# A change to a kernel

A Trainium2 kernel in Tile. Each change is traced through the code before it is run; then its result is given, and at the end why.

## The inputs

From the reference program:

~~~python
kernel_name = 'mk_adj_seq_d1_adj_256_870abe'
def setup_inputs(seed: int = 0):
    np.random.seed(seed)
    _w = jnp.asarray
    def _rec_inputs():
        import jax
        import jax.numpy as jnp
        _gk = jax.random.key(seed)
        x = -9.806e-05 + 1 * jax.random.normal(jax.random.fold_in(_gk, 1), (16, 1024, 256), jnp.float32)
        _a = jax.random.bernoulli(jax.random.fold_in(_gk, 2), 0.00390625, (1024, 1024))
        _a = jnp.logical_or(_a, jnp.swapaxes(_a, -1, -2))
        _a = jnp.logical_or(_a, jnp.eye(1024, dtype=bool))
        _af = _a.astype(jnp.float32)
        _af = _af * jax.random.uniform(jax.random.fold_in(_gk, 3), (1024, 1024), jnp.float32, 0.05, 0.189921)
        adj = _af
        return x, adj
    x, adj = _rec_inputs()
    def _L0_gnn_setup():
        import jax, jax.numpy as jnp
        import numpy as np
        B, C, D = (16, 128, 256)
        key = jax.random.key(seed)
        ks = jax.random.split(key, 12)
        s = 0.05
        return {'h_t': jax.random.normal(ks[0], (B, C, D), jnp.float32), 'A_a': jax.random.normal(ks[1], (C, C), jnp.float32) * s, 'A_m': jax.random.normal(ks[2], (C, C), jnp.float32) * s, 'W1': jax.random.normal(ks[3], (2 * D, D), jnp.float32) * s, 'b1': jax.random.normal(ks[4], (D,), jnp.float32) * s, 'W2': jax.random.normal(ks[5], (D, 1), jnp.float32) * s, 'b2': jax.random.normal(ks[6], (1,), jnp.float32) * s, 'Wa': jax.random.normal(ks[7], (D, D), jnp.float32) * s, 'ba': jax.random.normal(ks[8], (D,), jnp.float32) * s, 'Wm': jax.random.normal(ks[9], (D, D), jnp.float32) * s, 'bm': jax.random.normal(ks[10], (D,), jnp.float32) * s, 'beta1': jnp.float32(1.0), 'beta2': jnp.float32(1.0), 'beta3': jnp.float32(1.0)}
    _L0_gnn_all = _L0_gnn_setup()
    _L0_gnn_in = {k: v for k, v in _L0_gnn_all.items() if k in ('W1', 'b1', 'W2', 'b2', 'Wa', 'ba', 'Wm', 'bm', 'beta1', 'beta2', 'beta3', )}
    del _L0_gnn_all
    return {
        "x": x,
        "adj": adj,
        "L0_gnn_W1": _L0_gnn_in["W1"],
        "L0_gnn_b1": _L0_gnn_in["b1"],
        "L0_gnn_W2": _L0_gnn_in["W2"],
        "L0_gnn_b2": _L0_gnn_in["b2"],
        "L0_gnn_Wa": _L0_gnn_in["Wa"],
        "L0_gnn_ba": _L0_gnn_in["ba"],
        "L0_gnn_Wm": _L0_gnn_in["Wm"],
        "L0_gnn_bm": _L0_gnn_in["bm"],
        "L0_gnn_beta1": _L0_gnn_in["beta1"],
        "L0_gnn_beta2": _L0_gnn_in["beta2"],
        "L0_gnn_beta3": _L0_gnn_in["beta3"],
    }
~~~

## The kernel

This version passes the check below.

~~~python
from contextlib import ExitStack
import concourse.bass as bass
import concourse.tile as tile
from concourse import bass_isa, mybir
from concourse._compat import with_exitstack
FP = mybir.dt.float32
FR = mybir.dt.float32r
I32 = mybir.dt.int32
AF = mybir.ActivationFunctionType
ALU = mybir.AluOpType
AX = mybir.AxisListType
P = 128
@with_exitstack
def kernel_body(
    ctx: ExitStack,
    tc: tile.TileContext,
    x: bass.AP,
    xT: bass.AP,
    adj: bass.AP,
    adjT: bass.AP,
    W1: bass.AP,
    b1: bass.AP,
    W2: bass.AP,
    b2: bass.AP,
    Wa: bass.AP,
    ba: bass.AP,
    Wm: bass.AP,
    bm: bass.AP,
    beta1: bass.AP,
    beta2: bass.AP,
    beta3: bass.AP,
    out: bass.AP,
):
    nc = tc.nc
    B, N, D = x.shape
    NT = N // P
    DC = D // P
    GB = 4
    NG = B // GB
    GD = GB * D
    W = 64
    NW = P // W
    TW = 5
    E = TW * P
    S = 24
    V = 32
    HALVES = [[0], [0], [0, 1], [1], [1]]
    OFF = [0, V, 2 * V, 4 * V, 5 * V, 6 * V]
    RC = 5 + S
    BIG = float(N * N)
    assert D == 256 and DC == 2 and NW == 2 and S % 8 == 0
    const = ctx.enter_context(tc.tile_pool(name="const", bufs=1))
    dram = ctx.enter_context(tc.tile_pool(name="dram", bufs=1, space=bass.MemoryType.DRAM))
    table = [dram.tile([N, 2 * GD], FP, name=f"table{g}") for g in range(NG)]
    adj_flat = adjT.rearrange("v (u one) -> (v u) one", one=1)
    x_rows = x.rearrange("b n d -> n b d")
    xT_rows = xT.rearrange("b (c p) n -> p (b c) n", p=P)
    def load_rows(src, n, name):
        t = const.tile([P, n], FP, name=name)
        nc.scalar.dma_start(t, bass.AP(tensor=src.tensor, offset=src.offset, ap=[[0, P], [1, n]]))
        return t
    def load_weights(src, name):
        t = const.tile([P, DC, D], FP, name=name)
        nc.scalar.dma_start(t, src.rearrange("(c p) k -> p c k", p=P))
        return t
    w_u = load_weights(W1[0:D], "w_u")
    w_v = load_weights(W1[D:2 * D], "w_v")
    b1_b = load_rows(b1, D, "b1_b")
    w2_b = load_rows(W2, D, "w2_b")
    b2_b = load_rows(b2, 1, "b2_b")
    def fixed(shape, name, dt=FP):
        return const.tile(shape, dt, name=name)
    ones = fixed([P, 2], "ones")
    nc.vector.memset(ones[:, 0:1], 1.0)
    nc.vector.memset(ones[:, 1:2], -1.0)
    ukey = fixed([P, N], "ukey")
    nc.vector.tensor_tensor_scan(ukey, ones[:, 0:1].to_broadcast([P, N]), ones[:, 1:2].to_broadcast([P, N]),
                                 float(N + 1), ALU.mult, ALU.add)
    upto = fixed([P, E], "upto")
    nc.vector.tensor_scalar(upto, ukey[:, :E], -1.0, float(N), ALU.mult, ALU.add)
    rows32 = fixed([P, 32], "rows32")
    nc.vector.transpose(rows32, upto[:, :32])
    row = rows32[:, 0:1]
    for q in range(1, P // 32):
        sl = slice(32 * q, 32 * q + 32)
        nc.vector.tensor_scalar(row[sl], row[sl], float(32 * q), None, ALU.add)
    late = fixed([P, 1], "late")
    nc.vector.tensor_scalar(late, row, float(W), None, ALU.is_ge)
    soon = fixed([P, 1], "soon")
    nc.vector.tensor_scalar(soon, row, float(W), None, ALU.is_lt)
    inw = fixed([P, 1], "inw")
    nc.vector.scalar_tensor_tensor(inw, late, -float(W), row, ALU.mult, ALU.add)
    upper = fixed([P, 1], "upper")
    nc.vector.tensor_scalar(upper, inw, float(V), None, ALU.is_ge)
    lower = fixed([P, 1], "lower")
    nc.vector.tensor_scalar(lower, inw, float(V), None, ALU.is_lt)
    MID = TW // 2
    until = fixed([P, 1], "until")
    nc.vector.tensor_scalar(until, upper, float((TW - 1 - MID) * P), float((MID + 1) * P), ALU.mult, ALU.add)
    since = fixed([P, 1], "since")
    nc.vector.tensor_scalar(since, upper, float(MID * P), None, ALU.mult)
    base = fixed([P, 1], "base")
    nc.vector.tensor_scalar(base, upper, float(E), None, ALU.mult)
    ahead = fixed([P, P], "ahead")
    below = fixed([P, P], "below")
    hv = fixed([P, 2 * NW, 1], "hv")
    for q in range(2 * NW):
        nc.vector.tensor_tensor(hv[:, q, :], late if q // 2 else soon, upper if q % 2 else lower, ALU.mult)
    nc.vector.memset(below, 0.0)
    for q in range(2 * NW):
        c = slice(q * V, (q + 1) * V)
        nc.vector.tensor_scalar(ahead[:, c], upto[:, c], row, hv[:, q, :], ALU.is_le if q % 2 else ALU.is_gt, ALU.mult)
        if q % 2:
            nc.vector.tensor_scalar(ahead[:, c], ahead[:, c], -1.0, None, ALU.mult)
            nc.vector.tensor_copy(below[:, c], hv[:, q - 1, :].to_broadcast([P, V]))
    slot_of = fixed([P, NW, TW], "slot_of")
    for w in range(NW):
        nc.vector.tensor_scalar(slot_of[:, w, :], upto[:, :TW], float(P), row, ALU.mult, ALU.add)
    swap = fixed([P, P], "swap", FR)
    for w in range(NW):
        nc.vector.tensor_scalar(swap[:, w * W:(w + 1) * W], upto[:, (1 - w) * W:(2 - w) * W], row, None, ALU.is_equal)
    ident = fixed([P, P], "ident")
    nc.vector.tensor_scalar(ident, upto[:, :P], row, None, ALU.is_equal)
    place = fixed([P, 2, V], "place")
    nc.vector.tensor_copy(place.rearrange("p k v -> p (k v)"), upto[:, :W])
    slot, nth = upto, upto[:, :S]
    unit = fixed([P, P], "unit", FR)
    nc.vector.tensor_scalar(unit, upto[:, :P], 0.0, None, ALU.is_ge)
    edge = fixed([P, 1], "edge")
    nc.vector.tensor_scalar(edge, inw, 0.0, None, ALU.is_equal)
    def spread(parts, v):
        nc.vector.tensor_copy(parts, v)
        nc.vector.tensor_tensor(parts[W:], v[W:], parts[W:].bitcast(FP), ALU.subtract)
        nc.vector.tensor_scalar(parts, parts.bitcast(FP), edge, None, ALU.mult)
    b1_p = fixed([P, D], "b1_p", FR)
    spread(b1_p, b1_b)
    bias_p = fixed([P, D], "bias_p", FR)
    uidx = const.tile([P, NT * NW, TW], I32, name="uidx")
    vidx = const.tile([P, NT * NW, TW], I32, name="vidx")
    val = const.tile([P, NT * NW, TW], FP, name="val")
    onehot = const.tile([P, NT * NW, OFF[TW]], mybir.dt.bfloat16, name="onehot")
    whose = const.tile([P, NT * NW, E], mybir.dt.uint8, name="whose")
    thr = const.tile([P, NT], FP, name="thr")
    rest = const.tile([P, NT], FP, name="rest")
    nc.gpsimd.memset(val, 0.0)
    turns = const.tile([P, NT + 1], I32, name="turns")
    main = ctx.enter_context(ExitStack())
    gat = main.enter_context(tc.tile_pool(name="gat", bufs=1))
    one = main.enter_context(tc.tile_pool(name="one", bufs=1))
    big = main.enter_context(tc.tile_pool(name="big", bufs=2))
    hts = main.enter_context(tc.tile_pool(name="hts", bufs=NT + 2))
    wk = main.enter_context(tc.tile_pool(name="wk", bufs=3))
    psc = main.enter_context(tc.tile_pool(name="psc", bufs=2, space=bass.MemoryType.PSUM))
    psa = main.enter_context(tc.tile_pool(name="psa", bufs=1, space=bass.MemoryType.PSUM))
    psm = main.enter_context(tc.tile_pool(name="psm", bufs=2, space=bass.MemoryType.PSUM))
    def small(name):
        return psm.tile([P, 512], FP, name="misc")
    def aside(vt):
        return psc.tile([P, GD], FP, name="pc") if vt < EARLY else small("pl")
    def lists(vt):
        key = big.tile([P, N], FP, name="key", bufs=2)
        nc.sync.dma_start(key, adjT[vt * P:(vt + 1) * P, :])
        yield
        R = wk.tile([P, RC], FP, name="R", bufs=2)
        top = R[:, 5:5 + S]
        count = wk.tile([P, 1], FP, name="count", bufs=2)
        unread = one.tile([P, N], mybir.dt.uint8, name="unread")
        nc.vector.scalar_tensor_tensor(key, key, 0.0, ukey, ALU.not_equal, ALU.mult)
        nc.scalar.activation(unread, key, AF.Sign, accum_out=count)
        for s in range(0, S, 8):
            yield
            nc.vector.max(top[:, s:s + 8], key)
            if s + 8 < S:
                nc.vector.scalar_tensor_tensor(key, key, top[:, s + 7:s + 8], key, ALU.is_lt, ALU.mult)
        used = wk.tile([P, S], FP, name="used", bufs=2)
        nc.vector.tensor_scalar(used, top, 0.0, None, ALU.is_gt, ALU.add, accum_out=R[:, 0:1])
        nc.vector.tensor_scalar(R[:, 2:3], row, float(N), float(vt * P * N), ALU.mult, ALU.add)
        nc.vector.memset(R[:, 3:4], 1.0)
        nc.vector.tensor_copy(R[:, 4:5], inw)
        yield
        pw = aside(vt)
        nc.tensor.matmul(pw[:, 0:1], ahead, R[:, 0:1], start=True, stop=True)
        nc.tensor.matmul(pw[:, 1:2], below, R[:, 0:1], start=True, stop=True)
        yield
        first = R[:, 1:2]
        nc.vector.tensor_tensor(first, pw[:, 0:1], base, ALU.add)
        from_ = wk.tile([P, 1], FP, name="from", bufs=2)
        nc.vector.tensor_tensor(from_, pw[:, 1:2], since, ALU.max)
        held = wk.tile([P, 1], FP, name="held", bufs=2)
        nc.vector.tensor_scalar(held, first, -1.0, until, ALU.mult, ALU.add)
        nc.vector.tensor_scalar(held, held, 0.0, R[:, 0:1], ALU.max, ALU.min)
        nc.vector.scalar_tensor_tensor(held, first, from_, held, ALU.is_ge, ALU.mult)
        nc.vector.tensor_tensor(R[:, 0:1], held, first, ALU.add)
        nc.vector.tensor_tensor(rest[:, vt:vt + 1], count, held, ALU.subtract)
        mark = big.tile([P, E], FP, name="made")
        nc.vector.tensor_scalar(mark, slot, R[:, 0:1], None, ALU.is_lt)
        none = wk.tile([P, 1], FP, name="none", bufs=2)
        nc.vector.tensor_scalar(none, held, 0.0, float(N + 1), ALU.is_equal, ALU.mult)
        nc.vector.tensor_scalar(held, held, -1.0, None, ALU.add)
        nc.vector.scalar_tensor_tensor(mark, slot, first, mark, ALU.is_ge, ALU.mult)
        last = wk.tile([P, 1], FP, name="last", bufs=2)
        nc.vector.scalar_tensor_tensor(used, nth, held, top, ALU.is_equal, ALU.mult, accum_out=last)
        nc.vector.tensor_tensor(thr[:, vt:vt + 1], last, none, ALU.add)
        yield
        RR = wk.tile([P, NW, RC], FP, name="RR", bufs=2)
        few = wk.tile([P, E], mybir.dt.uint8, name="few", bufs=2)
        nc.scalar.copy(few, mark)
        for w, mine in enumerate((soon, late)):
            nc.vector.tensor_scalar(RR[:, w, :], R, mine, None, ALU.mult)
            for h in range(2):
                nc.scalar.dma_start(whose[h * W:(h + 1) * W, vt * NW + w, :], few[w * W:(w + 1) * W])
        pe = aside(vt)
        for j in range(TW):
            nc.tensor.matmul(pe[:, j * NW * RC:(j + 1) * NW * RC], mark[:, j * P:(j + 1) * P],
                             RR.rearrange("p w r -> p (w r)"), start=True, stop=True)
        yield
        M = NW * TW
        L = wk.tile([P, M, RC], FP, name="L", bufs=2)
        nc.scalar.copy(L.rearrange("p (w j) r -> p w j r", w=NW),
                       pe[:, :M * RC].rearrange("p (j w r) -> p w j r", w=NW, r=RC))
        yield
        s_of = wk.tile([P, M], FP, name="s_of", bufs=2)
        nc.vector.tensor_tensor(s_of, slot_of.rearrange("p w j -> p (w j)"), L[:, :, 1], ALU.subtract)
        eq = wk.tile([P, M, S], FP, name="eq", bufs=1)
        nc.vector.tensor_tensor(eq, nth.unsqueeze(1).to_broadcast([P, M, S]),
                                s_of.unsqueeze(2).to_broadcast([P, M, S]), ALU.is_equal)
        nc.vector.tensor_tensor(eq, eq, L[:, :, 5:], ALU.mult)
        k_of = wk.tile([P, M], FP, name="k_of", bufs=2)
        nc.vector.tensor_reduce(k_of, eq, AX.X, ALU.add)
        sl = slice(vt * NW, (vt + 1) * NW)
        nc.vector.tensor_scalar(uidx[:, sl].rearrange("p w j -> p (w j)"), k_of, -1.0, float(N), ALU.mult, ALU.add)
        nc.vector.tensor_tensor(k_of, L[:, :, 2], k_of, ALU.subtract)
        nc.vector.scalar_tensor_tensor(k_of, L[:, :, 3], -BIG, k_of, ALU.mult, ALU.add)
        nc.vector.tensor_scalar(vidx[:, sl].rearrange("p w j -> p (w j)"), k_of, BIG + N, None, ALU.add)
        col = L.rearrange("p (w j) r -> p w j r", w=NW)
        for q in range(2):
            j = slice(q * MID, q * MID + MID + 1)
            nc.vector.tensor_tensor(
                onehot[:, sl, q * 3 * V:(q + 1) * 3 * V].rearrange("p w (j v) -> p w j v", j=3),
                place[:, q, :].unsqueeze(1).unsqueeze(1).to_broadcast([P, NW, 3, V]),
                col[:, :, j, 4:5].to_broadcast([P, NW, 3, V]), ALU.is_equal)
        wanted.extend((i, j) for i in range(vt * NW, (vt + 1) * NW) for j in range(TW))
    wanted = []
    def fetch_val(n):
        for i, j in wanted[:n]:
            nc.gpsimd.indirect_dma_start(
                out=val[:, i, j:j + 1], out_offset=None, in_=adj_flat,
                in_offset=bass.IndirectOffsetOnAxis(ap=vidx[:, i, j:j + 1], axis=0),
                bounds_check=N * N - 1, oob_is_err=False)
        del wanted[:n]
    longest = const.tile([P, NT], FP, name="longest")
    def count_rest():
        most = const.tile([P, 1], FP, name="most")
        nc.vector.tensor_reduce(most, longest, AX.X, ALU.max)
        nc.vector.tensor_copy(turns[:, :NT], longest)
        nc.vector.tensor_copy(turns[:, NT:], most)
    due = {}
    def after(step, f):
        due.setdefault(step, []).append(f)
    hTs = {}
    def load_hT(k):
        g, nt = divmod(k, NT)
        hTs[k] = hts.tile([P, GB, DC, P], FP, name="hT")
        nc.sync.dma_start(hTs[k].rearrange("p b c n -> p (b c) n"),
                          xT_rows[:, g * GB * DC:(g + 1) * GB * DC, nt * P:(nt + 1) * P])
    def copy_h(k):
        g, nt = divmod(k, NT)
        nc.scalar.dma_start(table[g][nt * P:(nt + 1) * P, GD:].rearrange("n (b d) -> n b d", b=GB),
                            x_rows[nt * P:(nt + 1) * P, g * GB:(g + 1) * GB, :])
    def half_product(p, hT, wt, h, begun):
        for bb in range(2):
            for i in range(DC):
                nc.tensor.matmul(p[:, bb * D:(bb + 1) * D], hT[:, 2 * h + bb, i, :], wt[:, i, :],
                                 start=(i == 0 and not begun), stop=(i == DC - 1), skip_group_check=begun)
    def add_row(p, parts):
        nc.tensor.matmul(p, unit, parts.unsqueeze(1).to_broadcast([P, 2, D]),
                         start=True, stop=False, skip_group_check=True)
    def rows(k):
        g, nt = divmod(k, NT)
        tab = big.tile([P, GD], FP, name="tab")
        for h in range(2):
            step = yield
            c = slice(2 * h * D, (2 * h + 2) * D)
            p = small("p")
            half_product(p, hTs[k], w_u, h, False)
            nc.scalar.copy(tab[:, c], p)
        after(step + 1, lambda: nc.sync.dma_start(table[g][nt * P:(nt + 1) * P, :GD], tab))
    cuts = {}
    def halves(k):
        X = cuts[k] = big.tile([P, NW, GD], FR, name="X")
        low = one.tile([P, GD], FR, name="low")
        for h in range(2):
            step = yield
            c = slice(2 * h * D, (2 * h + 2) * D)
            p = small("p")
            add_row(p, b1_p)
            half_product(p, hTs[k], w_v, h, True)
            nc.scalar.copy(X[:, 0, c], p)
            after(step + 1, lambda c=c, p=p: nc.vector.tensor_tensor(
                low[:, c], p, X[:, 0, c].bitcast(FP), ALU.subtract))
        yield
        nc.scalar.copy(X[W:, 1, :], X[W:, 0, :].bitcast(FP))
        for h in range(2):
            yield
            c = slice(2 * h * D, (2 * h + 2) * D)
            pl = small("pl")
            nc.tensor.matmul(pl, swap, low[:, c], start=True, stop=True)
            for w in range(NW):
                s = slice((1 - w) * W, (2 - w) * W)
                nc.scalar.copy(X[s, w, c], pl[s])
    NF = 5
    fetched = []
    for i in range(NF):
        t = gat.tile([P, 2 * GD], FP, name=f"fetched{i}")
        nc.gpsimd.memset(t, 0.0)
        fetched.append(t)
    def chain(*gens):
        for gen in gens:
            yield from gen
    EARLY = 3
    engines = mybir.EngineType
    main.enter_context(tc.manual_schedule(
        engines={engines.PE, engines.DVE, engines.Activation, engines.Pool, engines.SP}))
    def do(step):
        for f in due.pop(step, ()):
            f()
    def go(gen, step):
        try:
            gen.send(step)
        except StopIteration:
            pass
    pair = [lists(0), lists(1)]
    next(pair[0])
    load_hT(0)
    next(pair[1])
    load_hT(1)
    made, at = 2, 0
    OP = 2 * NT
    piece = parts = None
    for m in range(OP):
        step = m - OP - 10
        k, h = divmod(m, 2)
        if h == 0:
            if k + 2 < NT:
                load_hT(k + 2)
            copy_h(k)
            piece = rows(k)
            next(piece)
        go(piece, step)
        if m in (4, 5, 6, 10, 11):
            if m == 4:
                parts = halves(0)
                next(parts)
            go(parts, step)
        for _ in range((m + 1) * 10 * EARLY // OP - m * 10 * EARLY // OP):
            i = at % 2 if pair[at % 2] else (at + 1) % 2
            at += 1
            if pair[i] and next(pair[i], 0) == 0:
                pair[i] = lists(made) if made < EARLY else None
                made += 1
                if pair[i]:
                    next(pair[i])
                if made == 3:
                    fetch_val(2)
        do(step)
        if m == OP - 6:
            w_a = load_weights(Wa, "w_a")
            w_m = load_weights(Wm, "w_m")
            bias = load_rows(bm, D, "bias")
            ba_b = load_rows(ba, D, "ba_b")
            be1 = load_rows(beta1, 1, "be1")
            be2 = load_rows(beta2, 1, "be2")
            be3 = load_rows(beta3, 1, "be3")
    for i in range(2):
        for _ in pair[i] or ():
            pass
    do(-10)
    load_hT(NT)
    copy_h(NT)
    def scale_late():
        nc.vector.tensor_scalar(ba_b, ba_b, be2, None, ALU.mult)
        nc.vector.scalar_tensor_tensor(bias, bias, be3, ba_b, ALU.mult, ALU.add)
        spread(bias_p, bias)
        nc.vector.tensor_scalar(w_a, w_a, be2, None, ALU.mult)
        nc.vector.tensor_scalar(w_m, w_m, be3, None, ALU.mult)
    after(3, scale_late)
    T = TW * NW
    BS = NG * NT
    def where(n):
        k, s = divmod(n, T)
        g, vt = divmod(k, NT)
        w, j = divmod(s, TW)
        return k, g, vt, w, j
    marks, pcs, accs, evs, hbs, LTs, lefts = {}, {}, {}, {}, {}, {}, {}
    def fetch(n):
        k, g, vt, w, j = where(n)
        nc.gpsimd.indirect_dma_start(
            out=fetched[n % NF], out_offset=None, in_=table[g],
            in_offset=bass.IndirectOffsetOnAxis(ap=uidx[:, vt * NW + w, j:j + 1], axis=0),
            bounds_check=N - 1, oob_is_err=False)
    def load_mark(q):
        marks[q] = big.tile([P, E], FR, name="mark")
        nc.scalar.copy(marks[q], whose[:, q % (NT * NW), :])
    def expand(n):
        k, g, vt, w, j = where(n)
        pcs[n] = psc.tile([P, GD], FP, name="pc")
        for h in range(2):
            c = slice(2 * h * D, (2 * h + 2) * D)
            nc.tensor.matmul(pcs[n][:, c], marks[n // TW][:, j * P:(j + 1) * P], cuts[k][:, w, c],
                             start=True, stop=True)
    def left_adj(n):
        k, g, vt, w, j = where(n)
        i = vt * NW + w
        m = len(HALVES[j])
        lefts[n] = wk.tile([P, m, GB, 2, V], FP, name=f"left{m}", bufs=3 if m == 1 else 1)
        nc.scalar.activation(lefts[n][:, :m, :, 0, :],
                             onehot[:, i, OFF[j]:OFF[j + 1]].rearrange("p (q v) -> p q v", q=m).unsqueeze(2)
                             .to_broadcast([P, m, GB, V]), AF.Copy, scale=val[:, i, j:j + 1])
    def gate(n):
        k, g, vt, w, j = where(n)
        t = big.tile([P, GB, D], FP, name="t")
        nc.vector.tensor_tensor(t, fetched[n % NF][:, :GD].rearrange("p (b d) -> p b d", b=GB),
                                pcs.pop(n).rearrange("p (b d) -> p b d", b=GB), ALU.add)
        sc = wk.tile([P, GB], FP, name="sc")
        for b in range(GB):
            nc.vector.scalar_tensor_tensor(t[:, b, :], t[:, b, :], 0.0, w2_b,
                                           ALU.max, ALU.mult, accum_out=sc[:, b:b + 1])
        gt = wk.tile([P, GB], FP, name="gt")
        nc.scalar.activation(gt, sc, AF.Sigmoid, bias=b2_b)
        for b in range(GB):
            m = len(HALVES[j])
            nc.scalar.activation(lefts[n][:, :m, b, 1, :], lefts[n][:, :m, b, 0, :], AF.Copy, scale=gt[:, b:b + 1])
    def aggregate(n):
        k, g, vt, w, j = where(n)
        left, f = lefts.pop(n), fetched[n % NF]
        for i, q in enumerate(HALVES[j]):
            first = j == (MID if q else 0)
            if first:
                accs[q] = psa.tile([P, 2, D], FP, name=f"acc{q}")
            for b in (0, 2, 1, 3):
                half, pair = divmod(b, 2)
                nc.tensor.matmul(accs[q][half * 2 * V:(half + 1) * 2 * V, pair, :],
                                 left[:, i, b].rearrange("p k v -> p (k v)"), f[:, GD + b * D:GD + (b + 1) * D],
                                 start=(first and pair == 0), stop=(j == (TW - 1 if q else MID)),
                                 skip_group_check=True)
    def half_end(n, q):
        evs[q] = one.tile([P, 2, D], FP, name=f"ev{q}")
        nc.scalar.copy(evs[q], accs.pop(q))
    def turn_over(k, w, q, step):
        if w == 0 and q == 0:
            LTs[k] = one.tile([P, 2, DC, 2, 2, P], FP, name="LT")
        LT = LTs[k]
        pt = small("pt")
        ev = evs.pop(q)
        for i in range(4):
            pair, c = divmod(i, DC)
            nc.tensor.transpose(pt[:, i * P:(i + 1) * P], ev[:, pair, c * P:(c + 1) * P], ident)
        v = slice(w * W + q * V, w * W + (q + 1) * V)
        nc.scalar.copy(LT.rearrange("p a c b k v -> p (a c b k) v")[:, :, v], pt.rearrange("p (i v) -> p i v", v=V))
        if not q:
            return
        v = slice(w * W, (w + 1) * W)
        def times_h():
            m = LT.rearrange("p a c b k v -> p (a c) b k v")[:, :, :, 0, v]
            nc.vector.tensor_tensor(m, m, hTs[k].rearrange("p (b a) c n -> p (a c) b n", b=2)[:, :, :, v], ALU.mult)
            if w == NW - 1:
                del hTs[k]
        after(step + 1, times_h)
    def block_end(k):
        g, vt = divmod(k, NT)
        hb = hbs[k]
        for h in range(2):
            for bb in range(2):
                step = yield
                if bb == 0:
                    pz = small("pz")
                    add_row(pz, bias_p)
                for i, wt in enumerate((w_m, w_a)):
                    for c in range(DC):
                        nc.tensor.matmul(pz[:, bb * D:(bb + 1) * D], LTs[k][:, bb, c, h, i, :], wt[:, c, :],
                                         start=False, stop=(i == 1 and c == DC - 1), skip_group_check=True)
            def add(h=h, pz=pz):
                nc.vector.scalar_tensor_tensor(hb[:, 2 * h:2 * h + 2, :], hb[:, 2 * h:2 * h + 2, :], be1,
                                               pz.rearrange("p (b d) -> p b d", b=2), ALU.mult, ALU.add)
            after(step + 1, add)
        after(step + 2, lambda: nc.sync.dma_start(
            out[g * GB:(g + 1) * GB, vt * P:(vt + 1) * P, :].rearrange("b p d -> p b d"), hb))
        del hbs[k], LTs[k]
    more = chain(*[lists(vt) for vt in range(EARLY, NT)])
    end = parts = piece = None
    load_mark(0)
    for n in range(2):
        expand(n)
    left_adj(0)
    for n in range(NF):
        fetch(n)
        fetch_val(2)
    total = BS * T
    for n in range(total + T):
        k, s = divmod(n, T)
        g, vt = divmod(k, NT)
        if s == 0 and k < BS:
            hbs[k] = big.tile([P, GB, D], FP, name="h_blk")
            nc.sync.dma_start(hbs[k], x_rows[vt * P:(vt + 1) * P, g * GB:(g + 1) * GB, :])
        if 1 <= n <= total:
            aggregate(n - 1)
            fetch_val(2)
            if n - 1 + NF < total:
                fetch(n - 1 + NF)
            if n % TW in (0, MID + 1):
                half_end(n - 1, 0 if n % TW else 1)
        if n < total:
            gate(n)
            if n + 1 < total:
                left_adj(n + 1)
        if n % TW == 1 and n // TW + 1 < total // TW:
            load_mark(n // TW + 1)
        do(n)
        if 0 < n < total:
            next(more, None)
        if s == 1 and k > 0:
            turn_over(k - 1, 1, 1, n)
        if s in (3, 4, 5, 6) and 0 < k <= BS:
            if s == 3:
                end = block_end(k - 1)
                next(end)
            go(end, n)
        if s == 7 and k < BS:
            turn_over(k, 0, 0, n)
            turn_over(k, 0, 1, n)
        if s == 9 and k < BS:
            turn_over(k, 1, 0, n)
        if k + 1 < BS and s in (0, 2, 3, 4, 7):
            if s == 0:
                parts = halves(k + 1)
                next(parts)
            go(parts, n)
        if s == 2 and k + NT + 1 < NG * NT:
            load_hT(k + NT + 1)
            copy_h(k + NT + 1)
        if n in (2, 3) or s in (8, 9) and k + NT + 1 < NG * NT:
            if s in (2, 8):
                piece = rows(NT if s == 2 else k + NT + 1)
                next(piece)
            go(piece, n)
        if n + 2 < total:
            expand(n + 2)
        if n == 60:
            nc.gpsimd.partition_all_reduce(longest, rest, P, bass_isa.ReduceOp.max)
            after(n + 12, count_rest)
    assert not due and next(more, None) is None
    main.close()
    any_left = nc.values_load(turns[0:1, NT:NT + 1], min_val=0, max_val=N,
                              skip_runtime_bounds_check_because="a count of at most N")
    with tc.If(any_left > 0):
        with ExitStack() as s2:
            fb = s2.enter_context(tc.tile_pool(name="fb", bufs=1))
            fw = s2.enter_context(tc.tile_pool(name="fw", bufs=2))
            fps = s2.enter_context(tc.tile_pool(name="fps", bufs=1, space=bass.MemoryType.PSUM))
            for vt in range(NT):
                hb = fb.tile([P, B, D], FP, name="fb_h")
                nc.sync.dma_start(hb, x_rows[vt * P:(vt + 1) * P, :, :])
                pvb = fb.tile([P, B, D], FP, name="fb_pv")
                for b in range(B):
                    hT = fw.tile([P, DC, P], FP, name="fb_hT")
                    nc.sync.dma_start(hT, xT_rows[:, b * DC:(b + 1) * DC, vt * P:(vt + 1) * P])
                    pp = fps.tile([P, D], FP, name="fb_pp")
                    for c in range(DC):
                        nc.tensor.matmul(pp, hT[:, c, :], w_v[:, c, :], start=(c == 0), stop=(c == DC - 1))
                    nc.vector.tensor_tensor(pvb[:, b, :], pp, b1_b, ALU.add)
                adj_b = fb.tile([P, N], FP, name="fb_adj")
                nc.sync.dma_start(adj_b, adjT[vt * P:(vt + 1) * P, :])
                key = fb.tile([P, N], FP, name="fb_key")
                nc.vector.scalar_tensor_tensor(key, adj_b, 0.0, ukey, ALU.not_equal, ALU.mult)
                nc.vector.scalar_tensor_tensor(key, key, thr[:, vt:vt + 1], key, ALU.is_lt, ALU.mult)
                am = fb.tile([P, 2, B, D], FP, name="fb_am")
                nc.vector.memset(am, 0.0)
                f = fb.tile([P, 2 * GD], FP, name="fb_f")
                nc.vector.memset(f, 0.0)
                n_turns = nc.values_load(turns[0:1, vt:vt + 1], min_val=0, max_val=N,
                                         skip_runtime_bounds_check_because="a count of at most N")
                with tc.For_i(0, n_turns, 1):
                    top = fw.tile([P, 8], FP, name="fb_top")
                    nc.vector.max(top, key)
                    idx = fw.tile([P, 1], I32, name="fb_idx")
                    nc.vector.tensor_scalar(idx, top[:, 0:1], -1.0, float(N), ALU.mult, ALU.add)
                    v1 = fw.tile([P, 1], FP, name="fb_val")
                    pick = fw.tile([P, N], FP, name="fb_pick", bufs=1)
                    nc.vector.scalar_tensor_tensor(pick, ukey, top[:, 0:1], adj_b, ALU.is_equal, ALU.mult,
                                                   accum_out=v1)
                    nc.vector.scalar_tensor_tensor(key, key, top[:, 0:1], key, ALU.is_lt, ALU.mult)
                    for g in range(NG):
                        nc.gpsimd.indirect_dma_start(
                            out=f, out_offset=None, in_=table[g],
                            in_offset=bass.IndirectOffsetOnAxis(ap=idx, axis=0),
                            bounds_check=N - 1, oob_is_err=False)
                        sc = fw.tile([P, GB], FP, name="fb_sc")
                        for b in range(GB):
                            hid = fw.tile([P, D], FP, name="fb_hid")
                            nc.vector.tensor_tensor(hid, f[:, b * D:(b + 1) * D], pvb[:, g * GB + b, :], ALU.add)
                            nc.vector.scalar_tensor_tensor(hid, hid, 0.0, w2_b, ALU.max, ALU.mult,
                                                           accum_out=sc[:, b:b + 1])
                        wt = fw.tile([P, GB], FP, name="fb_wt")
                        nc.scalar.activation(wt, sc, AF.Sigmoid, bias=b2_b)
                        nc.vector.tensor_scalar(wt, wt, v1, None, ALU.mult)
                        for b in range(GB):
                            hu = f[:, GD + b * D:GD + (b + 1) * D]
                            gb = g * GB + b
                            nc.vector.scalar_tensor_tensor(am[:, 0, gb, :], hu, v1, am[:, 0, gb, :],
                                                           ALU.mult, ALU.add)
                            nc.vector.scalar_tensor_tensor(am[:, 1, gb, :], hu, wt[:, b:b + 1], am[:, 1, gb, :],
                                                           ALU.mult, ALU.add)
                nc.vector.tensor_tensor(am[:, 0], am[:, 0], hb, ALU.mult)
                ob = out[:, vt * P:(vt + 1) * P, :].rearrange("b p d -> p b d")
                nc.sync.dma_start(hb, ob)
                for b in range(B):
                    pt = fps.tile([P, 2, DC, P], FP, name="fb_pt")
                    lt = fw.tile([P, 2, DC, P], FP, name="fb_lt")
                    for k in range(2):
                        for c in range(DC):
                            nc.tensor.transpose(pt[:, k, c, :], am[:, k, b, c * P:(c + 1) * P], ident)
                    nc.vector.tensor_copy(lt, pt)
                    pz = fps.tile([P, D], FP, name="fb_pz")
                    for k, w in enumerate((w_m, w_a)):
                        for c in range(DC):
                            nc.tensor.matmul(pz, lt[:, k, c, :], w[:, c, :],
                                             start=(k == 0 and c == 0), stop=(k == 1 and c == DC - 1))
                    nc.vector.tensor_tensor(hb[:, b, :], pz, hb[:, b, :], ALU.add)
                nc.sync.dma_start(ob, hb)
_W = ["W1", "b1", "W2", "b2", "Wa", "ba", "Wm", "bm", "beta1", "beta2", "beta3"]
_OUTS = [((16, 1024, 256), "float32")]
def kernel(**inputs):
    import numpy as _np
    import concourse.bacc as _bacc
    import concourse.tile as _tile
    from concourse import mybir as _mybir
    from concourse.bass_utils import run_bass_kernel_spmd as _run
    nc = _bacc.Bacc("TRN2", target_bir_lowering=False, num_devices=1)
    x, adj = _np.asarray(inputs["x"]), _np.asarray(inputs["adj"])
    laid = {"x": x, "xT": x.transpose(0, 2, 1), "adj": adj, "adjT": adj.T}
    for name in _W:
        a = _np.asarray(inputs["L0_gnn_" + name])
        laid[name] = a if name in ("W1", "Wa", "Wm") else a.reshape(-1)
    arrays, args = {}, []
    for name, a in laid.items():
        a = _np.ascontiguousarray(a)
        arrays[f"in_{name}_dram"] = a
        args.append(nc.dram_tensor(f"in_{name}_dram", a.shape, _mybir.dt.from_np(a.dtype), kind="ExternalInput").ap())
    for i, (shape, dtype) in enumerate(_OUTS):
        dt = _mybir.dt.from_np(_np.dtype(dtype))
        args.append(nc.dram_tensor(f"out_{i}_dram", shape, dt, kind="ExternalOutput").ap())
    with _tile.TileContext(nc) as tc:
        kernel_body(tc, *args)
    r = _run(nc, [arrays], core_ids=[0])
    return r.results[0]["out_0_dram"]
~~~

## The check

Each version is built for the chip and then run in the instruction-level simulator with its race detector on. The run must end, and the outputs must be finite and agree with the reference within bounds. A version can fail by a data race, a semaphore race, a deadlock, NaN or inf, wrong values, a read of memory that it has not written, or a refusal by the build. The simulator fills memory that was never written with NaN and refuses most reads of bytes that still belong to an earlier tile. Tile gives a tile its slot at its first write; tiles of one tag take their slots in the order in which the code first writes them, while other ready work may be reordered; a deadlock over slots is found when the kernel is built.

## Change 1, to the kernel above

~~~diff
--- before.py
+++ after.py
@@ -70,6 +70,8 @@
     b2_b = load_rows(b2, 1, "b2_b")
     def fixed(shape, name, dt=FP):
         return const.tile(shape, dt, name=name)
+    zero = fixed([P, 1], "zero")
+    nc.vector.memset(zero, 0.0)
     ones = fixed([P, 2], "ones")
     nc.vector.memset(ones[:, 0:1], 1.0)
     nc.vector.memset(ones[:, 1:2], -1.0)
@@ -156,14 +158,14 @@
     def small(name):
         return psm.tile([P, 512], FP, name="misc")
     def aside(vt):
-        return psc.tile([P, GD], FP, name="pc") if vt < EARLY else small("pl")
+        return psc.tile([P, GD], FP, name="pc") if vt < 2 else small("pl")
     def lists(vt):
         key = big.tile([P, N], FP, name="key", bufs=2)
         nc.sync.dma_start(key, adjT[vt * P:(vt + 1) * P, :])
         yield
-        R = wk.tile([P, RC], FP, name="R", bufs=2)
+        R = wk.tile([P, RC], FP, name="R", bufs=4)
         top = R[:, 5:5 + S]
-        count = wk.tile([P, 1], FP, name="count", bufs=2)
+        count = wk.tile([P, 1], FP, name="count", bufs=4)
         unread = one.tile([P, N], mybir.dt.uint8, name="unread")
         nc.vector.scalar_tensor_tensor(key, key, 0.0, ukey, ALU.not_equal, ALU.mult)
         nc.scalar.activation(unread, key, AF.Sign, accum_out=count)
@@ -172,7 +174,7 @@
             nc.vector.max(top[:, s:s + 8], key)
             if s + 8 < S:
                 nc.vector.scalar_tensor_tensor(key, key, top[:, s + 7:s + 8], key, ALU.is_lt, ALU.mult)
-        used = wk.tile([P, S], FP, name="used", bufs=2)
+        used = wk.tile([P, S], FP, name="used", bufs=4)
         nc.vector.tensor_scalar(used, top, 0.0, None, ALU.is_gt, ALU.add, accum_out=R[:, 0:1])
         nc.vector.tensor_scalar(R[:, 2:3], row, float(N), float(vt * P * N), ALU.mult, ALU.add)
         nc.vector.memset(R[:, 3:4], 1.0)
@@ -184,36 +186,37 @@
         yield
         first = R[:, 1:2]
         nc.vector.tensor_tensor(first, pw[:, 0:1], base, ALU.add)
-        from_ = wk.tile([P, 1], FP, name="from", bufs=2)
+        from_ = wk.tile([P, 1], FP, name="from", bufs=4)
         nc.vector.tensor_tensor(from_, pw[:, 1:2], since, ALU.max)
-        held = wk.tile([P, 1], FP, name="held", bufs=2)
+        held = wk.tile([P, 1], FP, name="held", bufs=4)
         nc.vector.tensor_scalar(held, first, -1.0, until, ALU.mult, ALU.add)
         nc.vector.tensor_scalar(held, held, 0.0, R[:, 0:1], ALU.max, ALU.min)
         nc.vector.scalar_tensor_tensor(held, first, from_, held, ALU.is_ge, ALU.mult)
         nc.vector.tensor_tensor(R[:, 0:1], held, first, ALU.add)
         nc.vector.tensor_tensor(rest[:, vt:vt + 1], count, held, ALU.subtract)
+        yield
         mark = big.tile([P, E], FP, name="made")
         nc.vector.tensor_scalar(mark, slot, R[:, 0:1], None, ALU.is_lt)
-        none = wk.tile([P, 1], FP, name="none", bufs=2)
+        none = wk.tile([P, 1], FP, name="none", bufs=4)
         nc.vector.tensor_scalar(none, held, 0.0, float(N + 1), ALU.is_equal, ALU.mult)
         nc.vector.tensor_scalar(held, held, -1.0, None, ALU.add)
         nc.vector.scalar_tensor_tensor(mark, slot, first, mark, ALU.is_ge, ALU.mult)
-        last = wk.tile([P, 1], FP, name="last", bufs=2)
+        last = wk.tile([P, 1], FP, name="last", bufs=4)
         nc.vector.scalar_tensor_tensor(used, nth, held, top, ALU.is_equal, ALU.mult, accum_out=last)
         nc.vector.tensor_tensor(thr[:, vt:vt + 1], last, none, ALU.add)
-        yield
         RR = wk.tile([P, NW, RC], FP, name="RR", bufs=2)
         few = wk.tile([P, E], mybir.dt.uint8, name="few", bufs=2)
         nc.scalar.copy(few, mark)
         for w, mine in enumerate((soon, late)):
             nc.vector.tensor_scalar(RR[:, w, :], R, mine, None, ALU.mult)
+        yield
+        for w in range(NW):
             for h in range(2):
                 nc.scalar.dma_start(whose[h * W:(h + 1) * W, vt * NW + w, :], few[w * W:(w + 1) * W])
         pe = aside(vt)
         for j in range(TW):
             nc.tensor.matmul(pe[:, j * NW * RC:(j + 1) * NW * RC], mark[:, j * P:(j + 1) * P],
                              RR.rearrange("p w r -> p (w r)"), start=True, stop=True)
-        yield
         M = NW * TW
         L = wk.tile([P, M, RC], FP, name="L", bufs=2)
         nc.scalar.copy(L.rearrange("p (w j) r -> p w j r", w=NW),
@@ -232,6 +235,8 @@
         nc.vector.tensor_tensor(k_of, L[:, :, 2], k_of, ALU.subtract)
         nc.vector.scalar_tensor_tensor(k_of, L[:, :, 3], -BIG, k_of, ALU.mult, ALU.add)
         nc.vector.tensor_scalar(vidx[:, sl].rearrange("p w j -> p (w j)"), k_of, BIG + N, None, ALU.add)
+        wanted.extend((i, j) for i in range(vt * NW, (vt + 1) * NW) for j in range(TW))
+        yield
         col = L.rearrange("p (w j) r -> p w j r", w=NW)
         for q in range(2):
             j = slice(q * MID, q * MID + MID + 1)
@@ -239,7 +244,6 @@
                 onehot[:, sl, q * 3 * V:(q + 1) * 3 * V].rearrange("p w (j v) -> p w j v", j=3),
                 place[:, q, :].unsqueeze(1).unsqueeze(1).to_broadcast([P, NW, 3, V]),
                 col[:, :, j, 4:5].to_broadcast([P, NW, 3, V]), ALU.is_equal)
-        wanted.extend((i, j) for i in range(vt * NW, (vt + 1) * NW) for j in range(TW))
     wanted = []
     def fetch_val(n):
         for i, j in wanted[:n]:
@@ -257,14 +261,17 @@
     due = {}
     def after(step, f):
         due.setdefault(step, []).append(f)
+    order = [(g, vt) for h in range(2) for g in range(2) for vt in range(h * NT // 2, (h + 1) * NT // 2)]
+    again = [(g, vt) for g, vt in order if vt >= NT // 2]
+    order += [(g, vt) for g in range(2, NG) for vt in range(NT)]
     hTs = {}
     def load_hT(k):
-        g, nt = divmod(k, NT)
+        g, nt = k
         hTs[k] = hts.tile([P, GB, DC, P], FP, name="hT")
         nc.sync.dma_start(hTs[k].rearrange("p b c n -> p (b c) n"),
                           xT_rows[:, g * GB * DC:(g + 1) * GB * DC, nt * P:(nt + 1) * P])
     def copy_h(k):
-        g, nt = divmod(k, NT)
+        g, nt = k
         nc.scalar.dma_start(table[g][nt * P:(nt + 1) * P, GD:].rearrange("n (b d) -> n b d", b=GB),
                             x_rows[nt * P:(nt + 1) * P, g * GB:(g + 1) * GB, :])
     def half_product(p, hT, wt, h, begun):
@@ -276,7 +283,7 @@
         nc.tensor.matmul(p, unit, parts.unsqueeze(1).to_broadcast([P, 2, D]),
                          start=True, stop=False, skip_group_check=True)
     def rows(k):
-        g, nt = divmod(k, NT)
+        g, nt = k
         tab = big.tile([P, GD], FP, name="tab")
         for h in range(2):
             step = yield
@@ -284,6 +291,8 @@
             p = small("p")
             half_product(p, hTs[k], w_u, h, False)
             nc.scalar.copy(tab[:, c], p)
+            if h == 1 and k in again:
+                del hTs[k]
         after(step + 1, lambda: nc.sync.dma_start(table[g][nt * P:(nt + 1) * P, :GD], tab))
     cuts = {}
     def halves(k):
@@ -294,7 +303,7 @@
             c = slice(2 * h * D, (2 * h + 2) * D)
             p = small("p")
             add_row(p, b1_p)
-            half_product(p, hTs[k], w_v, h, True)
+            half_product(p, hTs[order[k]], w_v, h, True)
             nc.scalar.copy(X[:, 0, c], p)
             after(step + 1, lambda c=c, p=p: nc.vector.tensor_tensor(
                 low[:, c], p, X[:, 0, c].bitcast(FP), ALU.subtract))
@@ -311,13 +320,9 @@
     NF = 5
     fetched = []
     for i in range(NF):
-        t = gat.tile([P, 2 * GD], FP, name=f"fetched{i}")
-        nc.gpsimd.memset(t, 0.0)
-        fetched.append(t)
-    def chain(*gens):
-        for gen in gens:
-            yield from gen
-    EARLY = 3
+        fetched.append(gat.tile([P, 2 * GD], FP, name=f"fetched{i}"))
+    def clear(i):
+        nc.scalar.copy(fetched[i], zero.to_broadcast([P, 2 * GD]))
     engines = mybir.EngineType
     main.enter_context(tc.manual_schedule(
         engines={engines.PE, engines.DVE, engines.Activation, engines.Pool, engines.SP}))
@@ -329,41 +334,39 @@
             gen.send(step)
         except StopIteration:
             pass
-    pair = [lists(0), lists(1)]
-    next(pair[0])
-    load_hT(0)
-    next(pair[1])
-    load_hT(1)
-    made, at = 2, 0
+    made = [lists(vt) for vt in range(NT)]
+    for i in range(2):
+        next(made[i])
+    turn = [order[i] for i in (*range(2 * NT // 2, 3 * NT // 2), *range(NT // 2))]
+    turn += [(1, vt) for _, vt in turn]
+    for i in range(NT):
+        load_hT(turn[i])
     OP = 2 * NT
+    m = 0
     piece = parts = None
-    for m in range(OP):
-        step = m - OP - 10
-        k, h = divmod(m, 2)
-        if h == 0:
-            if k + 2 < NT:
-                load_hT(k + 2)
-            copy_h(k)
-            piece = rows(k)
-            next(piece)
-        go(piece, step)
-        if m in (4, 5, 6, 10, 11):
-            if m == 4:
+    for t in range(1, 11):
+        step = t - 100
+        do(step)
+        for i in (2, 3, 0, 1):
+            if i < 2 or t >= 5:
+                next(made[i], None)
+        while m < t * OP // 10:
+            if m % 2 == 0:
+                copy_h(turn[m // 2])
+                piece = rows(turn[m // 2])
+                next(piece)
+            go(piece, step)
+            if m % 3 == 0 and m // 3 < NF:
+                clear(m // 3)
+            m += 1
+        if t in (7, 8, 9, 10):
+            if t == 7:
                 parts = halves(0)
                 next(parts)
             go(parts, step)
-        for _ in range((m + 1) * 10 * EARLY // OP - m * 10 * EARLY // OP):
-            i = at % 2 if pair[at % 2] else (at + 1) % 2
-            at += 1
-            if pair[i] and next(pair[i], 0) == 0:
-                pair[i] = lists(made) if made < EARLY else None
-                made += 1
-                if pair[i]:
-                    next(pair[i])
-                if made == 3:
-                    fetch_val(2)
-        do(step)
-        if m == OP - 6:
+            if t == 10:
+                go(parts, step)
+        if t == 8:
             w_a = load_weights(Wa, "w_a")
             w_m = load_weights(Wm, "w_m")
             bias = load_rows(bm, D, "bias")
@@ -371,26 +374,23 @@
             be1 = load_rows(beta1, 1, "be1")
             be2 = load_rows(beta2, 1, "be2")
             be3 = load_rows(beta3, 1, "be3")
+    do(11 - 100)
     for i in range(2):
-        for _ in pair[i] or ():
-            pass
-    do(-10)
-    load_hT(NT)
-    copy_h(NT)
+        load_hT(turn[NT + i])
+        copy_h(turn[NT + i])
     def scale_late():
         nc.vector.tensor_scalar(ba_b, ba_b, be2, None, ALU.mult)
         nc.vector.scalar_tensor_tensor(bias, bias, be3, ba_b, ALU.mult, ALU.add)
         spread(bias_p, bias)
         nc.vector.tensor_scalar(w_a, w_a, be2, None, ALU.mult)
         nc.vector.tensor_scalar(w_m, w_m, be3, None, ALU.mult)
-    after(3, scale_late)
+    after(8, scale_late)
     T = TW * NW
     BS = NG * NT
     def where(n):
         k, s = divmod(n, T)
-        g, vt = divmod(k, NT)
         w, j = divmod(s, TW)
-        return k, g, vt, w, j
+        return k, *order[k], w, j
     marks, pcs, accs, evs, hbs, LTs, lefts = {}, {}, {}, {}, {}, {}, {}
     def fetch(n):
         k, g, vt, w, j = where(n)
@@ -400,7 +400,7 @@
             bounds_check=N - 1, oob_is_err=False)
     def load_mark(q):
         marks[q] = big.tile([P, E], FR, name="mark")
-        nc.scalar.copy(marks[q], whose[:, q % (NT * NW), :])
+        nc.scalar.copy(marks[q], whose[:, order[q // NW][1] * NW + q % NW, :])
     def expand(n):
         k, g, vt, w, j = where(n)
         pcs[n] = psc.tile([P, GD], FP, name="pc")
@@ -418,7 +418,7 @@
                              .to_broadcast([P, m, GB, V]), AF.Copy, scale=val[:, i, j:j + 1])
     def gate(n):
         k, g, vt, w, j = where(n)
-        t = big.tile([P, GB, D], FP, name="t")
+        t = one.tile([P, GB, D], FP, name="t")
         nc.vector.tensor_tensor(t, fetched[n % NF][:, :GD].rearrange("p (b d) -> p b d", b=GB),
                                 pcs.pop(n).rearrange("p (b d) -> p b d", b=GB), ALU.add)
         sc = wk.tile([P, GB], FP, name="sc")
@@ -462,12 +462,12 @@
         v = slice(w * W, (w + 1) * W)
         def times_h():
             m = LT.rearrange("p a c b k v -> p (a c) b k v")[:, :, :, 0, v]
-            nc.vector.tensor_tensor(m, m, hTs[k].rearrange("p (b a) c n -> p (a c) b n", b=2)[:, :, :, v], ALU.mult)
+            nc.vector.tensor_tensor(m, m, hTs[order[k]].rearrange("p (b a) c n -> p (a c) b n", b=2)[:, :, :, v], ALU.mult)
             if w == NW - 1:
-                del hTs[k]
+                del hTs[order[k]]
         after(step + 1, times_h)
     def block_end(k):
-        g, vt = divmod(k, NT)
+        g, vt = order[k]
         hb = hbs[k]
         for h in range(2):
             for bb in range(2):
@@ -486,8 +486,20 @@
         after(step + 2, lambda: nc.sync.dma_start(
             out[g * GB:(g + 1) * GB, vt * P:(vt + 1) * P, :].rearrange("b p d -> p b d"), hb))
         del hbs[k], LTs[k]
-    more = chain(*[lists(vt) for vt in range(EARLY, NT)])
-    end = parts = piece = None
+    advance = {0: (2, 3), 1: (2,), 2: (3,), 3: (2,), 4: (3,), 5: (2,), 6: (3,), 7: (2,), 8: (3,)}
+    for i in range(4, NT):
+        for o in (0, 4, 5, 6, 7, 8, 9, 11, 13, 15, 17):
+            advance[20 * (i - 3) + o] = (i,)
+    loads = dict(zip((2, 6, 9, 13, 17, 23), turn[NT + 2:]))
+    at = dict(zip((1, 5, 7, 8, 9, 11, 15, 17, 18, 19, 21, 25, 27, 28, 29, 31), (k for k in turn[NT:] for _ in range(2))))
+    loads.update(zip((58, 64, 66, 68, 70, 72, 93, 103), again))
+    loads.update(zip((74, 80, 86, 90, 113, 123, 133, 143), ((2, vt) for vt in range(NT))))
+    at.update(zip((10 * i + s for i in range(7, 15) for s in (8, 9)), ((2, vt) for vt in range(NT) for _ in range(2))))
+    loads.update(zip((173, 183, 193, 203, 206, 209, 214, 223), ((3, vt) for vt in range(NT))))
+    at.update(zip((178, 179, 188, 189, 198, 199, 208, 209, 211, 215, 217, 218, 219, 221, 228, 229),
+                  ((3, vt) for vt in range(NT) for _ in range(2))))
+    begun = set(turn)
+    end = parts = piece = last = None
     load_mark(0)
     for n in range(2):
         expand(n)
@@ -498,8 +510,8 @@
     total = BS * T
     for n in range(total + T):
         k, s = divmod(n, T)
-        g, vt = divmod(k, NT)
         if s == 0 and k < BS:
+            g, vt = order[k]
             hbs[k] = big.tile([P, GB, D], FP, name="h_blk")
             nc.sync.dma_start(hbs[k], x_rows[vt * P:(vt + 1) * P, g * GB:(g + 1) * GB, :])
         if 1 <= n <= total:
@@ -516,8 +528,8 @@
         if n % TW == 1 and n // TW + 1 < total // TW:
             load_mark(n // TW + 1)
         do(n)
-        if 0 < n < total:
-            next(more, None)
+        for i in advance.get(n, ()):
+            next(made[i], None)
         if s == 1 and k > 0:
             turn_over(k - 1, 1, 1, n)
         if s in (3, 4, 5, 6) and 0 < k <= BS:
@@ -535,20 +547,22 @@
                 parts = halves(k + 1)
                 next(parts)
             go(parts, n)
-        if s == 2 and k + NT + 1 < NG * NT:
-            load_hT(k + NT + 1)
-            copy_h(k + NT + 1)
-        if n in (2, 3) or s in (8, 9) and k + NT + 1 < NG * NT:
-            if s in (2, 8):
-                piece = rows(NT if s == 2 else k + NT + 1)
+        if n in loads:
+            load_hT(loads[n])
+            if loads[n] not in begun or n < 30:
+                copy_h(loads[n])
+        if n in at:
+            if at[n] != last:
+                last = at[n]
+                piece = rows(last)
                 next(piece)
             go(piece, n)
         if n + 2 < total:
             expand(n + 2)
-        if n == 60:
+        if n == 100:
             nc.gpsimd.partition_all_reduce(longest, rest, P, bass_isa.ReduceOp.max)
             after(n + 12, count_rest)
-    assert not due and next(more, None) is None
+    assert not due and not hTs and all(next(x, None) is None for x in made)
     main.close()
     any_left = nc.values_load(turns[0:1, NT:NT + 1], min_val=0, max_val=N,
                               skip_runtime_bounds_check_because="a count of at most N")
~~~

### Trace

1. Hunks in order.
- `zero` [P,1] is added to const.
- `aside` takes tag "pc" only for vt < 2, else "misc".
- In `lists`, small tiles go to bufs=4 and yields move. `wanted.extend` now comes before the onehot writes.
- `order`, `again`, and tuple keys for `hTs`, `copy_h` and `rows` replace divmod.
- The Pool memset of `fetched` becomes an ACT `clear`. `chain` and `EARLY` go.
- The startup loop is rewritten over t = 1..10, and the old startup `fetch_val(2)` is removed.
- `scale_late` moves to step 8. `where`, `load_mark`, `times_h` and `block_end` use `order`. `t` goes to pool `one`.
- Tables `advance`, `loads` and `at` are added. The reduce moves to n = 100.

2. Yields in `lists`: 1 after the key DMA; 2, 3, 4 in the s loop; 5 after `R[:, 4:5]`; 6 after the `pw` matmuls; 7 after `rest`; 8 after `RR`; 9 after the `L` copy; 10 after `wanted.extend`. The eleventh `next` writes onehot and ends. Lists 0 and 1 get 1 + 10 = 11. Lists 2 and 3 get t = 5..10, six calls, then five each from `advance` (0,1,3,5,7 and 0,2,4,6,8). Lists 4..7 get 11 each, list 7 from n = 80 to 97. The reduce at n = 100 therefore sees every `rest`, and `longest` is read only at 112. The final assert holds.

3. Is each list ready before use? `order` gives vt 0..3 for k = 0..3 and vt 4 at k = 8. Fetches for k = 8 begin at n = 76, and list 4 ended at n = 37. vt 7 is first used at k = 11, while list 7 ends at 97 and its `uidx` is fetched from n = 106. This closes.

4. hT slots: NT + 2 = 10. Startup loads turn[0..9]. turn[10] at n = 2 takes the slot of (0,4), whose last reader is `rows` at startup. turn[14] at n = 17 takes the slot of (1,4), last read by `rows` at n = 5. turn[15] at n = 23 takes that of (1,5), read last at n = 8. The load at 58 finds the slot of (0,2) free, finished by n = 32. No cycle appears in these.

5. `clear`: m = 0, 3, 6, 9, 12 clears fetched 0..4, all before `fetch(0)`. `zero` has its memset. An ACT copy from SBUF to SBUF is legal. Closed by `m // 3 < NF`, with m reaching 15.

6. The "misc" tag in PSUM has two slots (`psm`, bufs=2). PSUM totals 4 + 2 + 2 = 8 banks, so it is full. At t = 10 the list loop runs i = 2, 3, 0, 1 first. The sixth `next` of list 2 writes `pw` through `small("pl")`, and the sixth of list 3 writes another. Neither is read in that call: the read is `nc.vector.tensor_tensor(first, pw[:, 0:1], base, ALU.add)`, in the seventh `next`. That comes from `advance[0] = (2, 3)` at n = 0.

7. What takes "misc" between those points? At t = 10, m runs 14 and 15, so `rows` makes two `p` tiles. Then `halves(0)` runs twice and makes two `pl` tiles (its t7 and t8 calls made `p`, t9 copied X). That is four further tiles while both slots hold `pw`. The first `p` needs the slot of list 2's `pw`, which frees only after the DVE read at n = 0.

8. Can the DVE reach that read? All five engines are under `tc.manual_schedule`, so the order on each is taken to be the code's. The DVE has, before it, `gate(0)`, which reads `pcs[0]`. `expand(0)` writes that on PE, after the `p` and `pl` matmuls of t = 10. So PE's `p` waits for the DVE read of `pw`, that read stands behind `gate(0)`, and `gate(0)` waits for a matmul behind `p`. The cycle holds with no dependence on timing. Before the change, startup lists (vt < 3) used "pc" and were finished before the first `expand`.

9. Would the cycle persist if the builder moved the `pw` read earlier? It depends only on data already available, so free reordering would dissolve it. The manual schedule is what makes it bind.

10. Values in that case: where is `val[:, 0, 0:1]` fetched before `left_adj(0)`? The old startup called `fetch_val(2)` once, covering (0,0) and (0,1). That call is gone. The remaining sequence is `left_adj(0)`, then `fetch(n)` with `fetch_val(2)`. The read therefore sees `nc.gpsimd.memset(val, 0.0)`, not NaN. lefts[0] is all zero, and 128 edge slots of block (g 0, vt 0) drop out of four batches. With adjacency weights of 0.05 to 0.19 on unit-normal h, the affected rows shift visibly. `left_adj(1)` comes after ten entries are fetched and is sound.

11. Remaining places. `t` in pool `one` has a single slot. Its users are all DVE in order, and Tile orders its reuse. `loads` for (1,·) at n < 30 copies h, and the `again` loads skip the copy because their tables are filled. Table 1 is complete by n = 31, with first use by `fetch` at n = 36 (step 40). Table 2's last `rows` is at n = 149, before step 160, and table 3's at n = 229, before step 240. The DMA store follows one step later, and Tile orders the gather behind it.

12. Two faults stand. The slot cycle on "misc" would be met first, at build, with list 2's and list 3's `pw` holding both slots across the startup `p` tiles. Behind it lies the missing edge value for step 0, giving finite wrong outputs if the build got through. The forecast is a deadlock, with wrong values as the alternative.

Verdict before the run: it deadlocks (chance of passing: 4 in 100).

### Result

The version deadlocked.

~~~text
DeadlockException: Deadlock detected!
Tile misc_517 (needed by I-518, InstMatmult from kernel.py::280) is waiting for a slot of tag 'misc' (without tag= or offset=, a tile's tag is its name) of pool 'psm' (bufs=2); all of that tag's slots are held by misc_505, misc_508.
If the tiles on a line above must be live at the same time, raise bufs= for their tag or give some of them another tag.
  line 666, in kernel: with _tile.TileContext(nc) as tc:
~~~

## Trying a fix

Steps 6 to 8 found it: misc_505 and misc_508 fit the `pw` tiles of lists 2 and 3, misc_517 the first `p` that `half_product` writes in `rows` at t = 10. Both reads must precede `gate(0)`. Step 10's missing `fetch_val(2)` needs restoring too.

~~~diff
--- before.py
+++ after.py
@@ -351,4 +351,6 @@
             if i < 2 or t >= 5:
                 next(made[i], None)
+            if i >= 2 and t == 10:
+                next(made[i], None)
         while m < t * OP // 10:
             if m % 2 == 0:
@@ -376,4 +378,5 @@
             be3 = load_rows(beta3, 1, "be3")
     do(11 - 100)
+    fetch_val(2)
     for i in range(2):
         load_hT(turn[NT + i])
@@ -487,5 +490,5 @@
             out[g * GB:(g + 1) * GB, vt * P:(vt + 1) * P, :].rearrange("b p d -> p b d"), hb))
         del hbs[k], LTs[k]
-    advance = {0: (2, 3), 1: (2,), 2: (3,), 3: (2,), 4: (3,), 5: (2,), 6: (3,), 7: (2,), 8: (3,)}
+    advance = {1: (2,), 2: (3,), 3: (2,), 4: (3,), 5: (2,), 6: (3,), 7: (2,), 8: (3,)}
     for i in range(4, NT):
         for o in (0, 4, 5, 6, 7, 8, 9, 11, 13, 15, 17):
~~~

Each `pw` is now read right after its matmuls, before the `p` tiles of t = 10, so both slots drain. Lists 2 and 3 make seven startup calls and four later ones, still eleven. Twenty entries are in `wanted` before the restored `fetch_val(2)`, so `left_adj(0)` gets its edge values. No tile is added. The remaining risk is an unseen slot cycle or race in the new `loads` and `at` tables, whose hT count peaks at ten of ten. Chance of passing: 85 in 100.

The patched version passed the check.

The run confirms that moving the two seventh calls to t = 10 cures the slot cycle; the patched version was not run on a chip. No run tested the `fetch_val(2)` hunk alone, so its need rests on the code. "Both reads must precede `gate(0)`" is stronger than the run shows: the patch moved both reads together, and no run moved one read alone. For lists 2 and 3 the patch gives up the separate step between the `pw` matmuls and the read.

## Why change 1 failed

The rule comes from the message: a tile waits until a slot of its tag is free. When every slot of the tag has its last read behind the waiting work in the queues' fixed order, none frees. The kernel before the change kept vt < 3 on "pc" and finished those lists before the first `expand`. Its startup `fetch_val(2)` likewise came before `left_adj(0)`; outside a run-time loop, a read of a tile sees only the writes that the code puts before it.

On a chip. The build stops while the instructions are being ordered, so no program exists and nothing reaches a chip.

The trace in hindsight. The forecast of a deadlock was right, and steps 6 to 8 decided it. The recount agrees: 6 + 5 calls for lists 2 and 3, and m = 14 and 15 at t = 10.

The result bears out step 8's reliance on the manual order. Step 9's remark on free reordering was not run. Step 10's second fault stands by the code: `left_adj(0)` reads `val` before any `fetch_val`, so it reads the zeros of the memset. No run showed it, nor the size of the error.

To carry over. When a generator's PSUM tiles move to a shared tag and its calls are rescheduled, count for each step the tiles written but not yet read against `bufs`, including across the boundary from the startup loop to the main loop. Where a new tile would exceed `bufs`, check that a read that frees a slot does not itself wait, through its queue or its data, for work behind the new tile's first write. When startup calls are dropped, check that each value still has a fetch before its first read.
